# A change to a kernel

A Trainium2 kernel in raw Bass. Each change is traced through the code before it is run; then its result is given, and at the end why.

## The inputs

From the reference program:

~~~python
kernel_name = 'mk_decoder_postln_d2_seqx_r4_aec3b8'
~~~

The reference program's inputs, by name, type and shape:

~~~text
x: float32 [32, 128, 256]
ctx_1024: float32 [32, 128, 256]
mask_BxS2_bk0: bool [32, 128]
L0_attn_a_param: float32 [256]
L0_attn_w_in: float32 [8, 32, 32]
L0_attn_b_in: float32 [8, 32]
L0_attn_w_a: float32 [8, 32, 32]
L0_attn_b_a: float32 [8, 32]
L0_xattn_Wq: float32 [256, 256]
L0_xattn_Wk: float32 [256, 256]
L0_xattn_Wv: float32 [256, 256]
L0_ffn_wg: float32 [256, 8]
L0_ffn_w1: float32 [8, 256, 1024]
L0_ffn_b1: float32 [8, 1024]
L0_ffn_w2: float32 [8, 1024, 256]
L0_ffn_b2: float32 [8, 256]
L1_attn_wq: float32 [256, 2, 128]
L1_attn_wk: float32 [256, 2, 128]
L1_attn_wv: float32 [256, 2, 128]
L1_attn_wo: float32 [2, 128, 256]
L1_xattn_Wq: float32 [256, 256]
L1_xattn_bq: float32 [256]
L1_xattn_Wk: float32 [256, 256]
L1_xattn_bk: float32 [256]
L1_xattn_Wv: float32 [256, 256]
L1_xattn_bv: float32 [256]
L1_xattn_Wo: float32 [256, 256]
L1_xattn_bo: float32 [256]
L1_ffn_hasher_w: float32 [32, 256]
L1_ffn_keys: float32 [64, 32]
L1_ffn_values_down: float32 [64, 256, 32]
L1_ffn_values_up: float32 [64, 32, 256]
L1_ffn_scale: float32 [1]
~~~

## The kernel

This version passes the check below. Parts that the changes do not touch are left out, as marked.

~~~python
from contextlib import ExitStack
import numpy as np
import concourse.bass as bass
from concourse import mybir
F32 = mybir.dt.float32
BF16 = mybir.dt.bfloat16
F32R = mybir.dt.float32r
I32 = mybir.dt.int32
U8 = mybir.dt.uint8
ALU = mybir.AluOpType
ACT = mybir.ActivationFunctionType
AX = mybir.AxisListType.X
P = 128
B, S, D = 32, 128, 256
NC_ = D // P
UB = 2
T = UB * S
UNITS = B // UB
# ... lines 19 to 22 left out
SLOTS = E0 * CAP
# ... lines 24 to 84 left out
    def take(self, shape, rounded=None):
        n = int(np.prod(shape[1:]))
        if rounded:
            self.at = -(-self.at // 8) * 8
        assert self.at + n <= self.size, (self.at + n, self.size)
        self.at += n
        if rounded:
            return self.view(rounded, self.at - n, shape)
        return self.shaped(self.tile[:, self.at - n:self.at], shape)
# ... lines 94 to 104 left out
class Unit:
    def __init__(self, i, c, m=2):
        self.i, self.c, self.m = i, c, m
        self.fixed = isinstance(i, int)
    @property
    def n(self):
        return self.c if self.fixed else self.i * self.m + self.c
    def div(self, k):
        return self.c // k if self.fixed else self.i * (self.m // k) + self.c // k
    @property
    def p(self):
        return self.c % 2
    def back(self, k):
        return Unit(self.i, self.c - k, self.m)
    def at(self, k, count):
        u = self.back(k)
        return u if not u.fixed or 0 <= u.n < count else None
def only(eng):
    return type(mybir.ALL_ENGINES)([eng.engine])
def pipelined(eng, count, lag, step, unroll=2, peel=0, first=0, tail=None, hint=False):
    head = lag + 2
    head += (count - head) % unroll
    for t in range(first, head):
        step(Unit(0, t, unroll))
    with eng.bass.Fori(0, (count - head - peel) // unroll, engines=only(eng), hint_back_edge=hint) as i:
        for j in range(unroll):
            step(Unit(i, head + j, unroll))
    for t in range(count - peel, count + (lag if tail is None else tail)):
        step(Unit(0, t, unroll))
def done(eng, sem, u, per=1):
    if u.fixed and u.n < 0:
        return
    eng.wait_ge(sem, (u.n + 1) * per)
# ... lines 138 to 141 left out
def landed4(eng, sems, u, per=1):
    if u.fixed and u.n < 0:
        return
    eng.wait_ge(sems[u.c % 4], (u.div(4) + 1) * (16 * per))
def decoder(nc, a, where, out):
    ctx = ExitStack()
    with ctx:
# ... lines 149 to 151 left out
        def sem(name):
            in_use.append(nc.alloc_semaphore(name))
            return in_use[-1]
        def sem2(name):
            return [sem(name + "_0"), sem(name + "_1")]
        psum = ctx.enter_context(nc.psum_tensor("psum", [P, 8, 512], F32))
        def bank(k):
            return psum[:, k, :]
# ... lines 160 to 162 left out
        cF_d = nc.dram_tensor("cF_d", [UNITS, P, NC_ * T], F32, kind="Internal").ap()
# ... lines 164 to 166 left out
        kv_d = nc.dram_tensor("kv_d", [UNITS, P, 2, NC_ * T], F32, kind="Internal").ap()
# ... lines 168 to 180 left out
        w = {n: arena_w.take([P, NC_, D]) for n in
             ("L0_xattn_Wq", "L0_xattn_Wk", "L0_xattn_Wv", "L1_attn_wq", "L1_attn_wk", "L1_attn_wv",
              "L1_attn_wo", "L1_xattn_Wk", "L1_xattn_Wv")}
# ... lines 184 to 201 left out
        arena_x = Arena(nc, -(-nc.sbuf_base // 32) * 32, sb("arena_x", [P, ARENA_X]), ARENA_X)
# ... lines 203 to 231 left out
        for g, name in enumerate(("L0_attn_w_in", "L0_attn_w_a")):
            for h in range(D // BW):
                c, r = divmod(h, P // BW)
# ... lines 235 to 244 left out
        for name in ("L1_xattn_Wq", "L1_xattn_Wk", "L1_xattn_Wv", "L1_xattn_Wo"):
# ... lines 246 to 286 left out
        def setup_sync(sp):
            sp.dma_start(const[:, 0:P], a["constants"][:, 0:P]).then_inc(s_const, 16)
            sp.dma_start(A["x"][:, 0], x_u[0]).then_inc(a_in[0], 16)
            for dst, src in loads:
                sp.dma_start(dst, src).then_inc(s_const, 16)
            sp.wait_ge(s_zero, 1)
            for dst, src in diag[::2]:
                sp.dma_start(dst, src).then_inc(s_diag, 16)
        def setup_pool(pool):
# ... lines 296 to 299 left out
            for dst, src in tables_in:
                pool.dma_start(dst, src).then_inc(s_tables, 16)
            for dst, src in weights_in:
                pool.dma_start(dst, src).then_inc(s_weights, 16)
        def setup_scalar(act):
            act.wait_ge(s_zero, 1)
            for dst, src in diag[1::2]:
                act.dma_start(dst, src).then_inc(s_diag, 16)
# ... lines 308 to 353 left out
        def ln_bn(dve, u, src, stats, sems):
            for b in range(UB):
                ins = nc.vector.bn_stats(stats[:, b, 0:6], src[:, b, :])
# ... lines 357 to 367 left out
        def ln_stats(dve, u, src, stats, sems):
            ln_bn(dve, u, src, stats, sems)
            ln_moments(dve, u, stats, sems)
            ln_eps(dve, u, stats, sems)
        def ln_apply(dve, u, src, dst, stats, sems):
            s_st, s_ag, s_rs, s_out = sems
            done(dve, s_rs, u)
            for b in range(UB):
                ins = nc.vector.tensor_scalar(dst[:, b, :], src[:, b, :], stats[:, b, 6:7], stats[:, b, 8:9],
# ... lines 377 to 382 left out
        def to_feature(dst, src):
            for c in range(NC_):
                for b in range(UB):
                    ins = nc.tensor.transpose(dst[:, c * T + b * S:c * T + (b + 1) * S],
                                              src[:, b, c * P:(c + 1) * P], ident)
            return ins
        def project_features(dst, name, src):
            for m in range(NC_):
                for c in range(NC_):
                    ins = nc.tensor.matmul(dst[:, m * T:(m + 1) * T], w[name][:, c, m * P:(m + 1) * P],
                                           src[:, c, :], start=(c == 0), stop=(c == NC_ - 1))
            return ins
        def project_rows(dst, name, src):
            for b in range(UB):
                for c in range(NC_):
                    ins = nc.tensor.matmul(dst[:, b * D:(b + 1) * D], src[:, c, b * S:(b + 1) * S],
                                           w[name][:, c, :], start=(c == 0), stop=(c == NC_ - 1))
            return ins
# ... lines 401 to 408 left out
        def low_part(dst, src, high):
            return nc.vector.tensor_tensor(dst, src, high.bitcast(F32), ALU.subtract)
# ... lines 411 to 438 left out
        a_gate, a_k, a_v, a_q, a_score, a_ret, a_logit = (
# ... lines 440 to 450 left out
        def a_sync(sp):
            def step(t):
# ... lines 453 to 459 left out
                if u3:
                    done(sp, a_cF, u3)
                    sp.dma_start(cF_d[u3.n], A["cF"][:, u3.p].rearrange("p c t -> p (c t)")).then_inc(a_cst[u3.p], 16)
# ... lines 463 to 465 left out
                if t.fixed and t.n == 2:
                    for dst, src in late:
                        sp.dma_start(dst, src).then_inc(s_late, 16)
                if t.fixed and t.n == UNITS:
                    m_weights(sp, Unit(0, 0))
                    m_weights(sp, Unit(0, 2))
                if t.fixed and t.n == UNITS + 1:
                    for k in range(2):
                        landed(sp, a_cst, Unit(0, 2 + k))
                    for k in range(4):
                        kv_load(sp, Unit(0, k, 4))
            pipelined(sp, UNITS, A_LAG, step)
        def a_tensor(pe):
            pe.wait_ge(s_vec, 1)
            pe.wait_ge(s_mask, 1)
            def project(dst, name, src, par=False):
                for m in range(NC_):
                    for c in range(NC_):
                        ws = w[name][:, c, m::2] if par else w[name][:, c, m * P:(m + 1) * P]
                        ins = nc.tensor.matmul(dst[:, m * T:(m + 1) * T], ws, src[:, c, :],
                                               start=(c == 0), stop=(c == NC_ - 1))
                return ins
            def step(t):
# ... lines 489 to 526 left out
                if u3:
                    done(pe, a_cF, u3)
                    done(pe, a_kt, u3.back(1), 2)
                    project(bank(5), "L0_xattn_Wk", A["cF"][:, u3.p], par=True).then_inc(a_k, 1)
# ... lines 531 to 537 left out
                if u3:
# ... lines 539 to 541 left out
                    project(bank(4), "L0_xattn_Wq", A["r1"][:, u3.p], par=True).then_inc(a_q, 1)
# ... lines 543 to 555 left out
                if u3:
# ... lines 557 to 562 left out
                    ins.then_inc(a_v, 1)
# ... lines 564 to 572 left out
                if t.fixed and t.n == UNITS + A_LAG - 2:
# ... lines 574 to 576 left out
                    kv_project(pe, Unit(0, 0, 4))
            pipelined(pe, UNITS, A_LAG, step)
        def a_scalar(act):
            act.wait_ge(s_setup, N_DECAY)
            act.wait_ge(a_init, 2)
            def step(t):
# ... lines 583 to 614 left out
                if u5:
                    done(act, aT_x2, u5)
                    done(act, a_logit, u5.back(2))
                    nc.scalar.activation(A["x2F"][:, u5.p], chunks(bank(0)), ACT.Copy).then_inc(a_x2F, 1)
                if u3:
                    done(act, aT_r1, u3)
                    done(act, a_r2, u3.back(2))
                    nc.scalar.activation(A["rT"][:, u3.p], seqs(bank(1)), ACT.Copy).then_inc(a_rT, 1)
                if u5:
                    done(act, a_logit, u5)
                    nc.scalar.activation(logits[:, bass.ds(u5.n * UB, UB), :],
                                         bank(7)[:, 256:256 + UB * E0].rearrange("p (b e) -> p b e", e=E0),
                                         ACT.Copy).then_inc(a_lg, 1)
                if u3:
                    done(act, a_v, u3)
                    done(act, a_ret, u3.back(2))
                    nc.scalar.activation(A["v"][:, u3.p], seqs(bank(6)), ACT.Copy).then_inc(a_vs, 1)
                if u2:
                    done(act, aT_c, u2)
                    done(act, a_v, u2.back(2))
                    landed(act, a_cst, u2.back(2))
                    nc.scalar.activation(A["cF"][:, u2.p], chunks(bank(3)), ACT.Copy).then_inc(a_cF, 1)
                if u0:
                    done(act, aT_x, u0)
                    done(act, a_r1, u0.back(2))
                    nc.scalar.activation(A["xF"][:, u0.p], chunks(bank(2)), ACT.Copy).then_inc(a_xF, 1)
            pipelined(act, UNITS, A_LAG, step)
        def a_vector(dve):
            def bc(name, n):
                return table(name)[:, None, :].broadcast_to([P, n, S])
            def xpos(src, cos, sin, t1, t2, s_t):
                q = src.rearrange("p (c b s) -> p c b s", c=NC_, b=UB)
                nc.vector.tensor_tensor(t1.rearrange("p c (b s) -> p (c b) s", b=UB),
                                        src.rearrange("p (n s) -> p n s", s=S), bc(cos, NC_ * UB),
# ... lines 649 to 652 left out
            def step(t):
# ... lines 654 to 688 left out
                if u3:
                    done(dve, a_k, u3)
# ... lines 691 to 709 left out
                if u3:
                    done(dve, a_q, u3)
# ... lines 712 to 729 left out
        def a_gpsimd(pool):
            def step(t):
# ... lines 732 to 744 left out
                if u2:
                    done(pool, a_h, u2)
                    done(pool, aT_r1, u2.back(2))
                    done(pool, a_q, u2.back(2))
# ... lines 749 to 774 left out
        KV = {"kv": arena_x.take([P, 4, 2, NC_ * T])}
# ... lines 776 to 789 left out
        KV["cF"] = arena_y.take([P, 4, NC_, T])
# ... lines 791 to 795 left out
        def r_vector(dve):
# ... lines 797 to 803 left out
            def first_max(src, m, oh):
                then(nc.vector.tensor_reduce(m, src, AX, ALU.max))
                then(nc.vector.tensor_tensor(R["eq"], src, over_e(m), ALU.is_equal))
# ... lines 807 to 848 left out
                                        ALU.is_equal).then_inc(r_oh, 1)
                then(nc.vector.tensor_tensor(R["block_id"][:, at, :],
                                             flat["slot2"][:, at, None].broadcast_to([P, n, NB + 1]),
                                             table("block")[:, None, :].broadcast_to([P, n, NB + 1]), ALU.is_ge))
                first = (part * n) % B
                nc.vector.tensor_tensor(R["block_id"][:, at, :], R["block_id"][:, at, :],
                                        table("token")[:, first:first + n, None].broadcast_to([P, n, NB + 1]),
                                        ALU.mult).then_inc(r_oh, 1)
            dve.wait_ge(m_w[0], 32)
            for j in range(M_BEFORE):
                split_piece(dve, Unit(0, 0), 0, j)
            dve.wait_ge(r_sums, 1)
            then(nc.vector.tensor_copy(R["sums"], bank(6)[:, 0:NB + 1]))
            nc.vector.tensor_tensor(slot_row[:, :], R["sums"][:, 0:NB], R["sums"][:, 1:NB + 1],
                                    ALU.subtract).then_inc(r_rows, 1)
        def r_scalar(act):
            act.wait_ge(r_v, RV_GAP)
            nc.scalar.activation(R["ex"], R["m2"], ACT.Exp).then_inc(r_ex, 1)
        def r_ranks(pe):
            pe.wait_ge(r_v, RV_ONEHOT)
            oh = R["oh"].rearrange("p c b e -> p (c b e)")
            nc.tensor.matmul(bank(0), table("before"), oh, start=True, stop=True)
            nc.tensor.matmul(bank(1), table("ones"), oh, start=True, stop=True).then_inc(r_rank, 1)
        def r_slot_rows(pe, part):
            pe.wait_ge(r_oh, 2 * (part + 1))
            n = KB // R_PARTS
            for k in range(part * n, (part + 1) * n):
                ins = nc.tensor.matmul(bank(6)[:, 0:NB + 1], R["lane_oh"][:, k, :], R["block_id"][:, k, :],
                                       start=(k == 0), stop=(k == KB - 1))
            if part == R_PARTS - 1:
# ... lines 879 to 885 stand in the diff
        def kv_project(pe, u):
            landed4(pe, kv_in, u)
            done(pe, kv_s, u.back(2), 2)
            project_features(bank(2 + 2 * u.p), "L1_xattn_Wk", KV["cF"][:, u.c % 4])
            project_rows(bank(3 + 2 * u.p), "L1_xattn_Wv", KV["cF"][:, u.c % 4]).then_inc(kv_p, 1)
        def kv_tensor(pe):
            for s, per in ((a_dec, 1), (a_vs, 1), (a_qr, 1), (a_qp, 2), (a_kt, 2), (a_r2, 1), (a_sc, 1),
                           (a_rT, 1), (a_x2F, 1), (a_lg, 1)):
                pe.wait_ge(s, UNITS * per)
            for n in range(1, KV_FIRST):
                kv_project(pe, Unit(0, n, 4))
                if n == 1:
                    r_ranks(pe)
                if n == 5:
                    r_slot_rows(pe, 0)
                if n == 6:
                    r_slot_rows(pe, 1)
                if n == 7:
                    r_slot_rows(pe, 2)
                    r_slot_rows(pe, 3)
        def kv_scalar(act):
            def step(u):
                done(act, kv_p, u)
                landed4(act, kv_st, u.back(4))
                nc.scalar.activation(KV["kv"][:, u.c % 4, 0], bank(2 + 2 * u.p), ACT.Copy).then_inc(kv_s, 1)
                nc.scalar.activation(KV["kv"][:, u.c % 4, 1], bank(3 + 2 * u.p), ACT.Copy).then_inc(kv_s, 1)
            for n in range(KV_FIRST):
                step(Unit(0, n, 4))
        def r_sync(sp):
            sp.wait_ge(s_setup, N_SETUP)
            for k in range(2):
                sp.wait_ge(a_cst[k], 16 * per_parity)
            sp.wait_ge(a_lg, UNITS)
            def step(t):
                u0, u2 = t.at(0, KV_FIRST), t.at(2, KV_FIRST)
                if u0 and u0.n >= 4:
                    kv_load(sp, u0)
                if u2:
                    done(sp, kv_s, u2, 2)
# ... lines 925 to 930 stand in the diff
        add("tensor", kv_tensor)
        add("sync", r_sync)
        MT = 512
        MS = MT // P
        TILES = SLOTS // MT
        HC = HID0 // P
        M = {}
        arena_y.reset()
        arena_x.reset()
        M["x"] = arena_x.take([P, 2, MS, D])
        M["y"] = arena_x.take([P, 2, MS, D])
        M["hr"] = arena_x.take([P, 4, MT])
        M["xF"] = arena_x.take([P, 2, 2, NC_, MT], "m_xF_parts")
        M["h"] = arena_x.take([P, 2, HC, MT], "m_h_parts")
        WN = NC_ * HID0
        M["w"] = arena_y.take([P, 2, 2, WN])
        M["w_high"] = arena_y.view("m_w_high", 0, [P, 2, 2, WN])
        M["w1_low"] = arena_y.take([P, 2, WN], "m_w1_low")
        M["w2_low"] = arena_x.take([P, 2, WN], "m_w2_low")
        M["piece"] = arena_y.take([P, WN // 4], "m_piece")
        b1_e = sb("b1_e", [P, 2, HC])
        m_w, m_b1 = sem2("m_w"), sem("m_b1")
        m_in, m_T, m_xh, m_xF = sem2("m_in"), sem("m_T"), sem("m_xh"), sem("m_xF")
        m_hp, m_hs, m_hh, m_hl, m_yp, m_y = (sem("m_" + n) for n in ("hp", "hs", "hh", "hl", "yp", "y"))
        m_wa, m_wb, m_ws = sem("m_wa"), sem("m_wb"), sem("m_ws")
        m_st = sem2("m_st")
        y_t = y_d.rearrange("(n q p) d -> n p q d", p=P, q=MS)
        w1_e = a["L0_ffn_w1"].rearrange("e (c p) h -> e p c h", p=P)
        w2_e = a["L0_ffn_w2"].rearrange("e (c p) d -> e p c d", p=P)
        PIECES, PW = 4, WN // 4
        def m_weights(sp, v):
            buf = (v.c // 2) % 2
            sp.dma_start(M["w"][:, buf, 0].rearrange("p (c h) -> p c h", c=NC_), w1_e[v.div(2)]).then_inc(m_w[buf], 16)
            sp.dma_start(M["w"][:, buf, 1].rearrange("p (c d) -> p c d", c=HC), w2_e[v.div(2)]).then_inc(m_w[buf], 16)
        def m_gpsimd(pool):
# ... lines 966 to 968 left out
            for n in range(TILES):
                u = Unit(0, n)
# ... lines 971 to 977 left out
        def m_sync(sp):
            def step(t):
                v = t.back(-2)
                if t.c % 2 == 0 and not (t.fixed and not 2 <= t.n < TILES - 2):
                    done(sp, m_yp, t.back(1))
                    m_weights(sp, v)
                u = t.at(2, TILES)
# ... lines 985 to 987 left out
            pipelined(sp, TILES, 2, step, unroll=4, peel=4)
        def m_tensor(pe):
            pe.wait_ge(kv_s, 2 * KV_FIRST)
            def step(t):
                u = t.at(1, TILES)
                if t.fixed and t.n == 1:
                    for k in range(4):
                        pe.wait_ge(kv_st[k], 16 * ((KV_FIRST + 3 - k) // 4))
                if u:
                    wb = (u.c // 2) % 2
                    w1 = [x.rearrange("p (c h) -> p c h", c=NC_) for x in (M["w_high"][:, wb, 0], M["w1_low"][:, wb])]
                    w2 = [x.rearrange("p (c d) -> p c d", c=HC) for x in (M["w_high"][:, wb, 1], M["w2_low"][:, wb])]
                    pe.wait_ge(m_ws, (u.div(2) + 1) * 2 * PIECES)
                    done(pe, m_xF, u, 2)
                    for m in range(HC):
                        if m >= 4:
                            pe.wait_ge(m_hh, u.n * HC + m - 3)
                        else:
                            done(pe, m_hh, u.back(1), HC)
                        for c in range(NC_):
                            ins = matmul_split(bank(2 + m % 4), [x[:, c, m * P:(m + 1) * P] for x in w1],
                                               [M["xF"][:, u.p, k, c, :] for k in range(2)], c == 0, c == NC_ - 1)
                        ins.then_inc(m_hp, 1)
                u0 = t.at(0, TILES)
                if u0:
                    landed(pe, m_in, u0, MS)
                    done(pe, m_xF, u0.back(1), 2)
                    for c in range(NC_):
                        for q in range(MS):
                            ins = nc.tensor.transpose(bank(c)[:, q * P:(q + 1) * P],
                                                      M["x"][:, u0.p, q, c * P:(c + 1) * P], ident)
                    ins.then_inc(m_T, 1)
                if u:
                    done(pe, m_y, u.back(1), 2)
                    for m in range(HC):
                        pe.wait_ge(m_hl, u.n * HC + (m + 1))
                        for q in range(MS):
                            ins = matmul_split(bank(6 + q // 2)[:, (q % 2) * D:(q % 2 + 1) * D],
                                               [M["h"][:, k, m, q * P:(q + 1) * P] for k in range(2)],
# ... lines 1027 to 1032 stand in the diff
                if u:
                    if u.c % 2 == 0:
                        act.wait_ge(m_b1, u.div(2) + 1)
                    for m in range(HC):
                        if m >= 4:
                            act.wait_ge(m_hl, u.n * HC + m - 3)
                        else:
                            done(act, m_hl, u.back(1), HC)
                        act.wait_ge(m_hp, u.n * HC + (m + 1))
                        nc.scalar.activation(M["hr"][:, m % 4, :], bank(2 + m % 4), ACT.Relu,
                                             bias=b1_e[:, (u.c // 2) % 2, m:m + 1]).then_inc(m_hs, 1)
                        if m == 0:
                            done(act, m_yp, u.back(1))
                        nc.scalar.activation(M["h"][:, 0, m, :], bank(2 + m % 4), ACT.Relu,
                                             bias=b1_e[:, (u.c // 2) % 2, m:m + 1]).then_inc(m_hh, 1)
                u0 = t.at(0, TILES)
                if u0:
                    done(act, m_T, u0)
                    done(act, m_hp, u0.back(2), HC)
                    for c in range(NC_):
                        nc.scalar.activation(M["xF"][:, u0.p, 0, c, :], bank(c), ACT.Copy).then_inc(m_xh, 1)
            pipelined(act, TILES, 1, step, unroll=4, peel=4)
        M_BEFORE = 4
        def split_piece(dve, v, which, k):
            buf, n = (v.c // 2) % 2, v.div(2) * (2 * PIECES) + (which * PIECES + k)
            at = slice(k * PW, (k + 1) * PW)
            low = (M["w1_low"], M["w2_low"])[which][:, buf, at]
            if not (v.fixed and n == 0):
                dve.wait_ge(m_ws, n)
            nc.vector.tensor_copy(M["piece"], M["w"][:, buf, which, at]).then_inc(m_wa, 1)
# ... lines 1063 to 1066 left out
        def m_vector(dve):
            def step(t):
                u = t.at(1, TILES)
                if u:
                    v = u.back(-2)
                    more = not (v.fixed and v.n >= TILES)
                    if u.c % 2 == 0:
                        done(dve, m_hs, u.back(3), HC)
                        nc.vector.tensor_scalar(b1_e[:, (u.c // 2) % 2, :],
                                                vec[:, bass.ds(u.div(2) * HC + V_B1, HC)], 0.0, None,
                                                ALU.add).then_inc(m_b1, 1)
                    for m in range(HC):
                        if m == 0:
                            done(dve, m_yp, u.back(1))
                        dve.wait_ge(m_hh, u.n * HC + (m + 1))
# ... lines 1082 to 1086 left out
                u0 = t.at(0, TILES)
                if u0:
                    done(dve, m_hp, u0.back(2), HC)
# ... lines 1090 to 1099 left out
            for k in range(M_BEFORE, 2 * PIECES):
                split_piece(dve, Unit(0, 0), k // PIECES, k % PIECES)
            pipelined(dve, TILES, 1, step, unroll=4, peel=4)
# ... lines 1103 to 1107 left out
        def m_end(sp):
            for k in range(2):
                sp.wait_ge(m_st[k], 16 * (TILES // 2))
# ... lines 1111 to 1114 left out
        for n in ("x2", "v", "x4"):
            C[n] = arena_y.take([P, 2, UB, D])
        C["x3"] = arena_y.take([P, 4, UB, D])
        C["y"] = arena_y.take([P, 2, TOP0, UB, D])
        C["x3F"] = arena_y.take([P, NC_, T])
        C["q"] = arena_y.take([P, 2, H1, T])
        C["k"] = arena_y.take([P, H1, T])
        C["t2q"] = arena_y.take([P, H1, T])
        C["t2k"] = arena_y.take([P, H1, T])
        C["e"] = arena_y.take([P, 2, UB * H1, S])
        C["pT"] = arena_y.take([P, UB * H1, S])
        C["oF"] = arena_y.take([P, H1, T])
        C["r"] = arena_y.take([P, UB, D])
        C["r4"] = arena_y.take([P, UB, D])
        C["mx"] = arena_y.take([P, UB * H1])
        C["sum"] = arena_y.take([P, 2, UB * H1])
        C["less"] = arena_y.take([P, UB * H1])
        C["rec"] = arena_y.take([P, UB * H1])
        c_idx_t = sb("c_idx_t", [P, 2, TOP0, UB], I32)
        C_st3, C_st4 = sb("C_st3", [P, UB, 12]), sb("C_st4", [P, UB, 12])
        c_in, c_y, c_st = sem2("c_in"), sem2("c_y"), sem2("c_st")
        c_idx, c_mix, c_x3T, c_q, c_k, c_v, c_S, c_pT, c_o, c_wo = (
            sem("c_" + n) for n in ("idx", "mix", "x3T", "q", "k", "v", "S", "pT", "o", "wo"))
        c_x3F, c_q2, c_k2, c_vs, c_ex, c_pTs, c_os = (
            sem("c_" + n) for n in ("x3F", "q2", "k2", "vs", "ex", "pTs", "os"))
        c_qt, c_qr, c_kt, c_kr, c_mx, c_sub, c_sum, c_p, c_r4 = (
            sem("c_" + n) for n in ("qt", "qr", "kt", "kr", "mx", "sub", "sum", "p", "r4"))
        ln3 = [sem("ln3_" + n) for n in ("st", "ag", "rs", "out")]
        ln4 = [sem("ln4_" + n) for n in ("st", "ag", "rs", "out")]
        c_x3, c_x4 = ln3[3], ln4[3]
# ... lines 1145 to 1188 stand in the diff
                    for k in range(4):
                        sp.wait_ge(kr_st[k], 16 * ((KV_REST + 3 - k) // 4))
                    for k in range(E_EARLY):
                        e_load(sp, Unit(0, k, 4))
            pipelined(sp, UNITS, C_LAG, step, unroll=4)
        def ln_shift(dve, u, stats, sems):
            done(dve, sems[0], u, 2)
            done(dve, sems[2], u.back(1), 2)
            nc.vector.tensor_scalar(stats[:, :, 9:10], stats[:, :, 7:8], LN_EPS, None, ALU.add)
            nc.vector.tensor_scalar(stats[:, :, 10:11], stats[:, :, 6:7], -1.0, None, ALU.mult).then_inc(sems[1], 1)
        def root_and_shift(pool, u, stats, sems):
            done(pool, sems[1], u)
            done(pool, sems[3], u.back(1))
            nc.gpsimd.tensor_tensor(stats[:, :, 8:9], stats[:, :, 9:10], minus_half[:, :, :], ALU.pow).then_inc(sems[2], 1)
            pool.wait_ge(sems[2], u.n * 2 + 1)
            nc.gpsimd.tensor_tensor(stats[:, :, 11:12], stats[:, :, 10:11], stats[:, :, 8:9],
                                    ALU.mult).then_inc(sems[2], 1)
        def ln_result(act, u, src, dst, stats, sems):
            done(act, sems[2], u, 2)
            for b in range(UB):
                ins = nc.scalar.activation(dst[:, b, :], src[:, b, :], ACT.Identity, scale=stats[:, b, 8:9],
                                           bias=stats[:, b, 11:12])
            ins.then_inc(sems[3], 1)
        def c_gpsimd(pool):
            def rope_sum(u, dst, t2, s_t, s_r):
                done(pool, s_t, u)
                nc.gpsimd.tensor_tensor(dst[0:64], dst[0:64], t2[0:64], ALU.add).then_inc(s_r, 1)
            def gather(u, kb):
                k, b = divmod(kb, UB)
                nc.gpsimd.indirect_dma_start(
                    out=C["y"][:, u.p, k, b, :], out_offset=None, in_=y_d,
                    in_offset=bass.IndirectOffsetOnAxis(ap=c_idx_t[:, u.p, k, b:b + 1], axis=0),
                    ).then_inc(c_y[u.p], 16)
            def step(t):
                u, u0, u1, u4 = t.at(0, UNITS), t.at(1, UNITS), t.at(2, UNITS), t.at(5, UNITS)
                if u4:
                    root_and_shift(pool, u4, C_st4, ln4)
                if u:
                    landed(pool, c_y, u.back(2), 4)
                    nc.gpsimd.tensor_copy(c_idx_t[:, u.p], slot_g[:, :, bass.ds(u.n * UB, UB)]).then_inc(c_idx, 1)
                    done(pool, c_idx, u)
                    carry(pool, 2)
                    done(pool, c_mix, u.back(2), 2)
                    carry(pool, 3)
                    gather(u, 0)
                if u0:
                    root_and_shift(pool, u0, C_st3, ln3)
                if u:
                    for kb in range(1, TOP0 * UB):
                        gather(u, kb)
                if u1:
                    rope_sum(u1, C["q"][:, u1.p], C["t2q"], c_qt, c_qr)
                    rope_sum(u1, C["k"], C["t2k"], c_kt, c_kr)
                if t.fixed and t.n == UNITS + 3:
                    e_prepare(pool, Unit(0, 0, 4))
            pipelined(pool, UNITS, C_LAG, step, unroll=4)
# ... lines 1245 to 1251 stand in the diff
                for h in range(H1):
                    for c in range(NC_):
                        ins = nc.tensor.matmul(bank(k)[:, h * T:(h + 1) * T], w[name][:, c, h * P:(h + 1) * P],
                                               C["x3F"][:, c, :], start=(c == 0), stop=(c == NC_ - 1))
# ... lines 1256 to 1265 stand in the diff
                    for n in range(UB * H1):
                        ins = nc.tensor.transpose(bank(5)[:, n * S:(n + 1) * S], C["e"][:, u3.p, n, :], ident)
                    ins.then_inc(c_pT, 1)
                if u1:
                    done(pe, c_x3F, u1)
                    project(u1, 1, "L1_attn_wq", c_q, (c_qt, c_q2))
                if u2:
                    done(pe, c_qr, u2)
                    done(pe, c_kr, u2)
# ... lines 1275 to 1280 stand in the diff
                    for b in range(UB):
                        for h in range(H1):
                            n = b * H1 + h
                            ins = nc.tensor.matmul(bank(4)[:, n * S:(n + 1) * S],
                                                   C["q"][:, u2.p, h, b * S:(b + 1) * S],
                                                   C["k"][:, h, b * S:(b + 1) * S], start=False,
                                                   stop=(n == UB * H1 - 1), skip_group_check=True)
# ... lines 1288 to 1299 stand in the diff
                                                   C["v"][:, u3.p, b, h * P:(h + 1) * P],
                                                   C["pT"][:, b * H1 + h, :], start=True, stop=True)
                    ins.then_inc(c_o, 1)
                if u1:
                    done(pe, c_vs, u1.back(1))
                    for b in range(UB):
                        for c in range(NC_):
                            ins = nc.tensor.matmul(bank(3)[:, b * D:(b + 1) * D], C["x3F"][:, c, b * S:(b + 1) * S],
                                                   w["L1_attn_wv"][:, c, :], start=(c == 0), stop=(c == NC_ - 1))
                    ins.then_inc(c_v, 1)
                if u3:
                    done(pe, c_r4, u3.back(1))
                    done(pe, c_os, u3)
                    for b in range(UB):
                        for h in range(H1):
                            ins = nc.tensor.matmul(bank(7)[:, b * D:(b + 1) * D], C["oF"][:, h, b * S:(b + 1) * S],
                                                   w["L1_attn_wo"][:, h, :], start=(h == 0), stop=(h == H1 - 1))
                    ins.then_inc(c_wo, 1)
                if t.fixed and t.n == UNITS + 2:
# ... lines 1319 to 1331 stand in the diff
                    nc.scalar.activation(C["pT"], heads(bank(5)), ACT.Copy).then_inc(c_pTs, 1)
                if u4:
                    landed(act, c_st, u4.back(2))
                    ln_result(act, u4, C["r4"], C["x4"][:, u4.p], C_st4, ln4)
                if u1:
                    done(act, c_q, u1)
# ... lines 1338 to 1343 stand in the diff
                if u3:
                    done(act, c_o, u3)
                    done(act, c_wo, u3.back(1))
                    nc.scalar.activation(C["oF"], chunks(bank(6)), ACT.Copy).then_inc(c_os, 1)
                if u2:
                    done(act, c_sub, u2)
                    done(act, c_pT, u2.back(2))
                    done(act, c_sum, u2.back(2))
                    for n in range(UB * H1):
                        ins = nc.scalar.activation(C["e"][:, u2.p, n, :], heads(bank(4))[:, n, :], ACT.Exp,
                                                   scale=1.0 / P, bias=C["less"][:, n:n + 1],
                                                   accum_out=C["sum"][:, u2.p, n:n + 1])
                    ins.then_inc(c_ex, 1)
                if t.fixed and t.n == UNITS + 2:
                    e_take_turned(act, Unit(0, 0, 4), 0)
                if u1:
                    done(act, c_k, u1)
                    done(act, c_S, u1.back(1))
                    nc.scalar.activation(C["k"][64:P], bank(2)[64:P, :].rearrange("p (h t) -> p h t", h=H1),
                                         ACT.Copy).then_inc(c_k2, 1)
                if u2:
                    done(act, c_sum, u2)
                    for n in range(UB * H1):
                        ins = nc.scalar.activation(C["e"][:, u2.p, n, :], C["e"][:, u2.p, n, :], ACT.Copy,
                                                   scale=C["rec"][:, n:n + 1])
                    ins.then_inc(c_p, 1)
                if u1:
                    done(act, c_v, u1)
                    done(act, c_o, u1.back(2))
                    nc.scalar.activation(C["v"][:, u1.p], seqs(bank(3)), ACT.Copy).then_inc(c_vs, 1)
                if t.fixed and t.n == UNITS + 2:
                    e_take_query(act, Unit(0, 0, 4), 1)
                if t.fixed and t.n == UNITS + 3:
                    e_keys(act, Unit(0, 0, 4))
            pipelined(act, UNITS, C_LAG, step, unroll=4)
        def c_vector(dve):
            def rope_products(src, dst, t2, s_t):
                s3 = heads(src)
# ... lines 1382 to 1393 left out
            def step(t):
# ... lines 1395 to 1434 left out
                if t.fixed and t.n == UNITS + 2:
                    for k in range(4):
                        dve.wait_ge(kr_st[k], 16 * ((KV_REST + 3 - k) // 4))
# ... lines 1438 to 1487 left out
        def e_load(sp, u):
# ... lines 1489 to 1494 left out
            sp.dma_start(X["kv"][:, u.p], kv_d[u.n]).then_inc(x_in[u.p], 16)
# ... lines 1496 to 1498 left out
        def e_sync(sp):
            def step(t):
# ... lines 1501 to 1510 left out
                if t.fixed and t.n == UNITS - 1:
                    d_load(sp, Unit(0, 0, 4))
                    d_load(sp, Unit(0, 1, 4))
            pipelined(sp, UNITS, E_LAG, step, unroll=4, peel=4, tail=E_TAIL)
            e_store(sp, Unit(0, UNITS - 2, 4))
            for part, per in ((x_ks, 4), (x_vs, 1), (x_q, 1), (x_mask, 1), (x_xb, 1)):
                sp.wait_ge(part, UNITS * per)
            d_spread(sp, Unit(0, 0, 4), None)
# ... lines 1519 to 1555 left out
        def e_query(pe, u, k):
            done(pe, x_xF, u)
            project_features(bank(k), "L1_xattn_Wq", X["x4F"]).then_inc(x_q, 1)
        def e_take_turned(act, u, k):
            done(act, x_xT, u)
            done(act, x_q, u.back(1))
            nc.scalar.activation(X["x4F"], chunks(bank(k)), ACT.Copy).then_inc(x_xF, 1)
# ... lines 1563 to 1577 left out
        def e_output(pe, u):
            seq_done(pe, x_at, u, 1)
            project_rows(bank(6), "L1_xattn_Wo", X["aF"][:, u.p]).then_inc(x_wo, 1)
        D0, D1 = Unit(0, 0, 4), Unit(0, 1, 4)
# ... lines 1582 to 1701 left out
        def e_scalar(act):
# ... lines 1703 to 1708 left out
            def less_rows(u, b):
                seq_done(act, x_mxT, u, b)
                seq_done(act, x_less, u.back(1), b, 2)
                nc.scalar.activation(X["mT"][:, b, :], bank(3)[:, 0:P], ACT.Copy).then_inc(x_mT, 1)
# ... lines 1713 to 1896 left out
        def d_piece(act, which, k):
# ... lines 1898 to 1901 left out
            nc.scalar.activation(K["piece"], K["v"][:, which, piece_at(k)], ACT.Copy).then_inc(d_va, 1)
# ... lines 1903 to 1908 left out
        def d_piece_high(act, which, k):
            n = which * SL + k
            act.wait_ge(d_vb, n + 1)
            nc.scalar.activation(K["v_high"][:, which, piece_at(k)], K["piece"].bitcast(F32),
                                 ACT.Copy).then_inc(d_vs, 1)
# ... lines 1914 to 1939 left out
        def d_sync(sp):
            def step(t):
# ... lines 1942 to 1944 left out
                if t.fixed and t.n == 2:
                    e_store(sp, Unit(0, UNITS - 1, 4))
# ... lines 1947 to 1954 left out
        def d_gpsimd(pool):
            def step(t):
                u2, u3 = t.at(2, UNITS), t.at(3, UNITS)
                for s in range(SL):
# ... lines 1959 to 1963 left out
                    if s == 1 and t.fixed and t.n == 2:
                        rstd(pool, Unit(0, UNITS - 1, 4), X_st, ln5)
# ... lines 1966 to 1996 left out
        def d_tensor(pe):
# ... lines 1998 to 2000 left out
            def up(u, s):
# ... lines 2002 to 2004 left out
                if u.fixed and u.n == 1 and s == 0:
                    seq_done(pe, x_at, Unit(0, UNITS - 1), 1)
# ... lines 2007 to 2014 left out
            def step(t):
                u0, u1, u2, u3 = (t.at(k, UNITS) for k in range(4))
                for s in range(SL):
                    if u2:
# ... lines 2019 to 2021 left out
                        if u2.fixed and u2.n == 0 and s == 2:
                            seq_done(pe, x_ex, Unit(0, UNITS - 1), 1, 2)
# ... lines 2024 to 2037 left out
                    if s == 1 and t.fixed and t.n == 2:
                        e_output(pe, Unit(0, UNITS - 1, 4))
# ... lines 2040 to 2048 left out
        def d_take_turned(act, u, k):
# ... lines 2050 to 2052 left out
            nc.scalar.activation(K["x5F"][:, u.p], chunks(bank(k)), ACT.Copy).then_inc(d_xF, 1)
        def d_take_hash(act, u, k):
            done(act, d_h, u)
            done(act, d_sim, u.back(1))
            nc.scalar.activation(K["hF"], bank(k)[0:PD, 0:T], ACT.Copy).then_inc(d_hF, 1)
        def d_take_similar(act, u):
            done(act, d_sim, u)
            done(act, d_top, u.back(1), N_TOP)
            nc.scalar.activation(K["sim"], bank(1)[:, T:T + UB * NE1].rearrange("p (b e) -> p b e", b=UB),
                                 ACT.Copy).then_inc(d_sims, 1)
# ... lines 2063 to 2065 left out
        def d_high_x5(act, u):
            done(act, d_xF, u)
            slice_done(act, d_z, u.back(2), SL - 1)
            nc.scalar.activation(K["x5P"][:, u.p, 0], K["x5F"][:, u.p], ACT.Copy).then_inc(d_xh, 1)
        def d_take_weights(act, u):
            done(act, d_wTp, u)
            done(act, d_wst, u.back(1), 32)
            nc.scalar.activation(K["wT"], bank(1)[:, T + S:T + 2 * S], ACT.Copy).then_inc(d_wT, 1)
        def d_scalar(act):
            def high(u, s):
                slice_done(act, d_g, u, s)
                slice_done(act, d_up, u, s - 4)
                nc.scalar.activation(K["gP"][:, s % 4, 0], K["g"][:, s % 2], ACT.Copy).then_inc(d_gh, 1)
# ... lines 2079 to 2157 left out
        def d_vector(dve):
            def step(t):
                u1, u2, u3 = t.at(1, UNITS), t.at(2, UNITS), t.at(3, UNITS)
                for s in range(SL):
# ... lines 2162 to 2174 left out
                    if s == 1 and t.fixed and t.n == 2:
                        e_residual(dve, Unit(0, UNITS - 1, 4))
                    if s == 2 and t.fixed and t.n == 2:
                        e_result(dve, Unit(0, UNITS - 1, 4))
# ... lines 2179 to 2218 left out
~~~

## The check

Each version is built for the chip and then run in the instruction-level simulator with its race detector on. The run must end, and the outputs must be finite and agree with the reference within bounds. A version can fail by a data race, a semaphore race, a deadlock, NaN or inf, wrong values, a read of memory that it has not written, or a refusal by the build. The simulator fills memory that was never written with NaN and refuses most reads of bytes that still belong to an earlier tile.

## Change 1, to the kernel above

~~~diff
--- before.py
+++ after.py
@@ -879,7 +879,9 @@
                 ins.then_inc(r_sums, 1)
         kv_in, kv_st = ([sem(f"{n}_{k}") for k in range(4)] for n in ("kv_in", "kv_st"))
         kv_p, kv_s = sem("kv_p"), sem("kv_s")
-        KV_FIRST = 9
+        KV_FIRST, KV_KEPT = 9, 3
+        cF_kept = [w["L0_xattn_W" + n] for n in ("q", "k", "v")]
+        kv_kept = sem("kv_kept")
         def kv_load(sp, u):
             done(sp, kv_p, u.back(4))
             sp.dma_start(KV["cF"][:, u.c % 4].rearrange("p c t -> p (c t)"), cF_d[u.n]).then_inc(kv_in[u.c % 4], 16)
@@ -925,6 +927,10 @@
                     sp.dma_start(kv_d[u2.n], KV["kv"][:, u2.c % 4]).then_inc(kv_st[u2.c % 4], 16)
             for n in range(KV_FIRST + 2):
                 step(Unit(0, n, 4))
+            for s in (a_q, a_k, a_v):
+                sp.wait_ge(s, UNITS)
+            for k in range(KV_KEPT):
+                sp.dma_start(cF_kept[k].rearrange("p c t -> p (c t)"), cF_d[KV_FIRST + k]).then_inc(kv_kept, 16)
         add("vector", r_vector)
         add("scalar", r_scalar)
         add("scalar", kv_scalar)
@@ -1027,6 +1033,11 @@
                                                [x[:, m, :] for x in w2], m == 0 and q % 2 == 0, m == HC - 1)
                     ins.then_inc(m_yp, 1)
             pipelined(pe, TILES, 1, step, unroll=4, peel=4)
+            pe.wait_ge(kv_kept, 16 * KV_KEPT)
+            pe.wait_ge(m_hh, TILES * HC)
+            project_features(bank(2), "L1_xattn_Wk", cF_kept[0])
+            project_rows(bank(3), "L1_xattn_Wv", cF_kept[0])
+            project_features(bank(4), "L1_xattn_Wk", cF_kept[1])
         def m_scalar(act):
             def step(t):
                 u = t.at(1, TILES)
@@ -1145,44 +1156,56 @@
         C_LAG = 5
         KV_REST = UNITS - KV_FIRST
         arena_x.reset(9216)
-        KV["cF_rest"] = arena_x.take([P, KV_REST, NC_, T])
+        KV["cF_rest"] = arena_x.take([P, KV_REST - KV_KEPT, NC_, T])
         arena_x.reset(13312)
         KV["kv_rest"] = arena_x.take([P, 4, 2, NC_ * T])
-        kr_in, kr_st = [sem(f"kr_in_{k}") for k in range(KV_REST)], [sem(f"kr_st_{k}") for k in range(4)]
+        kr_in, kr_st = [sem(f"kr_in_{k}") for k in range(KV_REST - KV_KEPT)], [sem(f"kr_st_{k}") for k in range(4)]
         kr_p, kr_s = sem("kr_p"), sem("kr_s")
         def kv_rest_load(sp, k):
-            sp.dma_start(KV["cF_rest"][:, k].rearrange("p c t -> p (c t)"),
-                         cF_d[KV_FIRST + k]).then_inc(kr_in[k], 16)
-        def kv_rest_tensor(pe):
-            for k in range(KV_REST):
-                pe.wait_ge(kr_in[k], 16)
-                done(pe, kr_s, Unit(0, k - 2), 2)
-                project_features(bank(4 + 2 * (k % 2)), "L1_xattn_Wk", KV["cF_rest"][:, k])
-                project_rows(bank(5 + 2 * (k % 2)), "L1_xattn_Wv", KV["cF_rest"][:, k]).then_inc(kr_p, 1)
-            pe.wait_ge(kr_s, 2 * KV_REST)
-        def kv_rest_scalar(act):
-            for k in range(KV_REST):
-                act.wait_ge(kr_p, k + 1)
-                landed4(act, kr_st, Unit(0, k - 4, 4))
-                for j in range(2):
-                    nc.scalar.activation(KV["kv_rest"][:, k % 4, j], bank(4 + 2 * (k % 2) + j),
-                                         ACT.Copy).then_inc(kr_s, 1)
-                act.wait_ge(kr_s, 2 * (k + 1))
-                act.dma_start(kv_d[KV_FIRST + k], KV["kv_rest"][:, k % 4]).then_inc(kr_st[k % 4], 16)
+            sp.dma_start(KV["cF_rest"][:, k - KV_KEPT].rearrange("p c t -> p (c t)"),
+                         cF_d[KV_FIRST + k]).then_inc(kr_in[k - KV_KEPT], 16)
+        HALF_BANK = (2, 3, 4, 5, 6, 7, 4, 5, 6, 7, 5, 6, 7, 6)
+        HALVES_MADE = 3
+        def kv_rest_tensor(pe, *halves):
+            for n in halves:
+                k, j = divmod(n, 2)
+                if k >= KV_KEPT:
+                    pe.wait_ge(kr_in[k - KV_KEPT], 16)
+                    src = KV["cF_rest"][:, k - KV_KEPT]
+                else:
+                    src = cF_kept[k]
+                if HALF_BANK[n] in HALF_BANK[:n]:
+                    pe.wait_ge(kr_s, max(m for m in range(n) if HALF_BANK[m] == HALF_BANK[n]) + 1)
+                if j == 0:
+                    ins = project_features(bank(HALF_BANK[n]), "L1_xattn_Wk", src)
+                else:
+                    ins = project_rows(bank(HALF_BANK[n]), "L1_xattn_Wv", src)
+                ins.then_inc(kr_p, 1)
+        def kv_rest_scalar(act, *halves):
+            for n in halves:
+                k, j = divmod(n, 2)
+                if n >= HALVES_MADE:
+                    act.wait_ge(kr_p, n + 1 - HALVES_MADE)
+                if j == 0:
+                    landed4(act, kr_st, Unit(0, k - 4, 4))
+                nc.scalar.activation(KV["kv_rest"][:, k % 4, j], bank(HALF_BANK[n]), ACT.Copy).then_inc(kr_s, 1)
+                if j == 1:
+                    act.wait_ge(kr_s, n + 1)
+                    act.dma_start(kv_d[KV_FIRST + k], KV["kv_rest"][:, k % 4]).then_inc(kr_st[k % 4], 16)
         def c_sync(sp):
             def step(t):
-                if t.fixed and t.n < 2:
-                    for k in ((0, 1), range(2, KV_REST))[t.n]:
-                        kv_rest_load(sp, k)
                 u = t.at(0, UNITS)
                 if u:
                     done(sp, c_mix, u.back(2), 2)
                     sp.dma_start(C["x2"][:, u.p], x2_u[u.n]).then_inc(c_in[u.p], 16)
+                if t.fixed and t.n == 1:
+                    for k in range(KV_KEPT, KV_REST):
+                        kv_rest_load(sp, k)
                 u = t.at(5, UNITS)
                 if u:
                     done(sp, c_x4, u)
                     sp.dma_start(x4_u[u.n], C["x4"][:, u.p]).then_inc(c_st[u.p], 16)
-                if t.fixed and t.n == 0:
+                if t.fixed and t.n == 2:
                     sp.dma_start(X["mask_u8"], a["mask"].rearrange("(a b) s -> a (b s)", a=1)
                                  .broadcast_to([P, B * S])).then_inc(x_mask_in, 16)
                 if t.fixed and t.n == UNITS:
@@ -1245,7 +1268,7 @@
         def heads(ap):
             return ap.rearrange("p (n s) -> p n s", s=S)
         def c_tensor(pe):
-            kv_rest_tensor(pe)
+            kv_rest_tensor(pe, 3, 4, 5)
             def project(u, k, name, s_out, read):
                 for r in read:
                     done(pe, r, u.back(1))
@@ -1256,10 +1279,18 @@
                 ins.then_inc(s_out, 1)
             def step(t):
                 u1, u2, u3 = (t.at(k, UNITS) for k in (2, 3, 4))
+                if t.fixed and t.n == 3:
+                    kv_rest_tensor(pe, 8, 9)
+                if t.fixed and t.n == 4:
+                    kv_rest_tensor(pe, 10, 11)
                 if u1:
                     done(pe, c_x3, u1)
                     done(pe, c_x3F, u1.back(1))
                     to_feature(bank(0), C["x3"][:, u1.c % 4]).then_inc(c_x3T, 1)
+                if t.fixed and t.n == 2:
+                    kv_rest_tensor(pe, 6, 7)
+                if t.fixed and t.n == 4:
+                    kv_rest_tensor(pe, 12)
                 if u3:
                     done(pe, c_p, u3)
                     done(pe, c_pTs, u3.back(1))
@@ -1275,6 +1306,8 @@
                     done(pe, c_q2, u2)
                     done(pe, c_k2, u2)
                     done(pe, c_ex, u2.back(1))
+                    if t.fixed and t.n == 3:
+                        pe.wait_ge(kr_s, 7)
                     nc.tensor.matmul(bank(4), ident_bf[:, :],
                                      causal_bf[:, None, :].broadcast_to([P, UB * H1, S]), start=True, stop=False,
                                      skip_group_check=True)
@@ -1288,12 +1321,16 @@
                     ins.then_inc(c_S, 1)
                 if t.fixed and t.n == UNITS + 2:
                     e_turn(pe, Unit(0, 0, 4), 0)
+                if t.fixed and t.n == 4:
+                    kv_rest_tensor(pe, 13)
                 if u1:
                     project(u1, 2, "L1_attn_wk", c_k, (c_kt, c_k2))
                 if u3:
                     done(pe, c_pTs, u3)
                     done(pe, c_vs, u3)
                     done(pe, c_os, u3.back(1))
+                    if t.fixed and t.n == 4:
+                        pe.wait_ge(kr_s, 2 * KV_REST)
                     for b in range(UB):
                         for h in range(H1):
                             ins = nc.tensor.matmul(bank(6)[:, h * T + b * S:h * T + (b + 1) * S],
@@ -1319,13 +1356,21 @@
                     e_query(pe, Unit(0, 0, 4), 1)
             pipelined(pe, UNITS, C_LAG, step, unroll=4)
         def c_scalar(act):
-            kv_rest_scalar(act)
+            kv_rest_scalar(act, *range(6))
             def step(t):
                 u0, u1, u2, u3, u4 = (t.at(k, UNITS) for k in (1, 2, 3, 4, 5))
+                if t.fixed and t.n == 3:
+                    kv_rest_scalar(act, 8, 9)
+                if t.fixed and t.n == 4:
+                    kv_rest_scalar(act, 10, 11)
                 if u1:
                     done(act, c_x3T, u1)
                     done(act, c_v, u1.back(1))
                     nc.scalar.activation(C["x3F"], chunks(bank(0)), ACT.Copy).then_inc(c_x3F, 1)
+                if t.fixed and t.n == 2:
+                    kv_rest_scalar(act, 6, 7)
+                if t.fixed and t.n == 4:
+                    kv_rest_scalar(act, 12)
                 if u3:
                     done(act, c_pT, u3)
                     done(act, c_o, u3.back(1))
@@ -1338,6 +1383,8 @@
                     done(act, c_S, u1.back(2))
                     nc.scalar.activation(C["q"][64:P, u1.p], bank(1)[64:P, :].rearrange("p (h t) -> p h t", h=H1),
                                          ACT.Copy).then_inc(c_q2, 1)
+                if t.fixed and t.n == 4:
+                    kv_rest_scalar(act, 13)
                 if u0:
                     done(act, c_r4, u0.back(4))
                     ln_result(act, u0, C["r"], C["x3"][:, u0.c % 4], C_st3, ln3)
~~~

### Trace

**Step 1. Hunks in order.**
- 879: KV_KEPT = 3. `cF_kept` names the slots of L0_xattn_Wq, Wk and Wv. New semaphore `kv_kept`.
- 925: r_sync waits a_q, a_k, a_v, then loads cF_d[9..11] into those slots.
- 1027: m_tensor's tail writes banks 2, 3, 4 (halves 0, 1, 2) without an increment.
- 1145: cF_rest shrinks to 4 units, loads move to t = 1, and halves are listed in HALF_BANK. The fence `kr_s, 2 * KV_REST` at the start is removed. The mask load moves to t = 2.
- 1245 to 1319: c_tensor runs halves 3-5 up front, 6,7 at t=2, 8,9 at t=3, and 10,11,12,13 at t=4. Waits kr_s ≥ 7 (before bank 4) and kr_s ≥ 14 (before bank 6) are added.
- 1319, 1338: c_scalar drains the halves at matching places.

**Step 2. The kept loads.** The slots are `[P, NC_, D]` = [128, 2, 256], and cF needs [128, 2, T] with T = 2*128 = 256, so each row is 512 elements. Could a projection still read the old weights? `project(bank(4), "L0_xattn_Wq", ...)` increments a_q, Wk increments a_k, and the last block a_v, once per unit. `sp.wait_ge(s, UNITS)` therefore follows all 16 reads of each. The source cF_d[9..11] was stored under a_cst, and r_sync opens with `sp.wait_ge(a_cst[k], 16 * per_parity)`. PE waits `kv_kept, 16 * KV_KEPT` = 48, the full sum of three DMAs, so a mixed partial count cannot release it. Other users of arena_w in omitted lines cannot be checked.

**Step 3. The tail of m_tensor.** Banks 2, 3, 4 were last read by the Relu activations. The second activation on each bank increments m_hh, and `pe.wait_ge(m_hh, TILES * HC)` comes after all of them. The operands are ordinary matmul operands of the same form as KV["cF"].

**Step 4. Who tells ScalarE that halves 0-2 exist?** kv_rest_scalar skips the kr_p wait for n < 3. The phase boundary (lines 1111-1114) is omitted. The old c-phase gather reads y_d after only its own c_idx and `carry` waits, which points to a boundary synchronising engines, but no printed line proves it. This stays open and the verdict does not lean on it.

**Step 5. Counts.** PE increments kr_p from half 3 on, so half n gives n - 2. ScalarE waits n + 1 - 3 = n - 2: half 3 waits 1, half 10 waits 8, half 13 waits 11. They agree. kr_s gains 1 per half, giving 14 = 2 * KV_REST at the end. Stores go out at j == 1 after `kr_s, n + 1`. Slot k % 4 is reused at k = 4, 5, 6 after landed4 on k = 0, 1, 2, which is 16 on kr_st[0], [1], [2]. kr_in has indices 0..3 for k = 3..6. cF_rest takes 4 * 512 = 2048 words from 9216, ending at 11264, below 13312.

**Step 6. Bank reuse among halves.** HALF_BANK by index: 0:2, 1:3, 2:4, 3:5, 4:6, 5:7, 6:4, 7:5, 8:6, 9:7, 10:5, 11:6, 12:7, 13:6. The waits are half 6: 3; half 7: 4; half 8: 5; half 9: 6; half 10: 8; half 11: 9; half 12: 10; half 13: 12. Each covers the previous half in its own bank.

**Step 7. Bank reuse between halves and attention work.** pipelined gives head = 7 + (16 - 7) % 4 = 8, so t = 0..7 are fixed and every special case runs.
- t = 2: half 7 has waited kr_s ≥ 4, so halves 0 and 1 are read before project writes bank 2 and the v matmul writes bank 3.
- t = 3: scores go into bank 4. Half 6 was its last occupant, and `pe.wait_ge(kr_s, 7)` covers it.
- t = 4: the output goes to bank 6 and wo to bank 7, after `pe.wait_ge(kr_s, 2 * KV_REST)`.
- t = 4: the transposes of u3 = unit 0 go into bank 5. Its last occupant is half 10, whose read makes kr_s 11. Which wait covers that?

**Step 8. Bank 5 at t = 4 on PE.** The order is half 10 (waits kr_s ≥ 8, writes bank 5), half 11 (≥ 9, bank 6), to_feature of unit 2, half 12 (≥ 10, bank 7), then `done(pe, c_p, u3)`, `done(pe, c_pTs, u3.back(1))` (unit -1, skipped) and `nc.tensor.transpose(bank(5)[:, n * S:(n + 1) * S], ...)`. The largest kr_s wait is 10, reached when half 9 has been read. Half 10 is not included.

**Step 9. Does another semaphore imply it?** ScalarE reads half 10 in `kv_rest_scalar(act, 10, 11)` at the start of its t = 4. c_p for unit 0 is incremented in its t = 3, where u2 = t.at(3) is unit 0. c_x3 for unit 2 comes from `ln_result(act, u0, ...)` with u0 = t.at(1), also t = 3. c_x3F for unit 1 comes from u1 = t.at(2), t = 3 as well. All precede the read of half 10. ScalarE's c_x3F of unit 2, which would follow it, is waited on by PE only later, before project. The kr_s ≥ 12 of half 13 also comes after the transposes. So nothing orders ScalarE's read of bank 5 before PE's transposes.

**Step 10. Consequence.** ScalarE may still be reading K features of unit 14 from bank 5 while TensorE overwrites them. The Trainium skill's PSUM page states that TensorE writing a bank while ScalarE reads the same bank and quadrant raises a collision and gives wrong data. Both accesses cover all partitions. Likely timing may separate them, as halves 11 and 12 lie between, but no wait does.

**Step 11. Hang check.** At t = 2, 3 and 4 each PE wait on kr_s names a read that ScalarE reaches earlier. Half 13 is written before PE's wait for 14, and ScalarE drains it after c_q2 of unit 2, whose c_q PE issues before half 13. No cycle appears.

**Step 12. Weighing.** Kept loads, counts, slots and most bank hand-overs close. The bank 5 hand-over from half 10 to the transposes of unit 0 has no ordering edge on any path through printed lines. The race detector should report it before values matter. The phase boundary of step 4 would be a second fault of the same kind if absent. Forecast: a data race on PSUM bank 5.

Verdict before the run: it fails with a data race (chance of passing: 8 in 100).

### Result

The version failed with a data race.

~~~text
PsumBankConflict: PSUM bank conflict (core 0): PE WRITE(psum) and the earlier Activation READ(psum) both use PSUM bank 5, partitions 0-31, and nothing orders them: the earlier instruction is Activation instruction #612 and engine PE is only synchronized with Activation instructions through #610.
Prior Instruction I-13893 : ACT Activation wait:S[kr_st_1]>=16 out=[dt.float32@arena_x_set+14336:[[23168, 128], [1, 512]]] in=[dt.float32@psum_set+2560:[[4096, 128], [1, 512]], 0, 1, 0] func=ActivationFunctionType.Copy  update:S[kr_s]++1
Current Instruction I-7238 :  PE Matmult wait:S[c_p]>=1 out=[dt.float32@psum_set+2560:[[4096, 128], [1, 128]]] in=[dt.float32@arena_w_set:[[10104, 128], [1, 128]], dt.float32@arena_y_set+10240:[[14464, 128], [1, 128]]] start_tensor_calc=True stop_tensor_calc=True is_transpose=True tile_size=(128, 128) tile_position=(0, 0) 
~~~

## Trying a fix

Steps 8 and 9 of the trace found this fault. The read of `arena_x_set+14336` is half 10 (slot 1, waiting on `kr_st_1`), Activation #612; the `c_p` >= 1 transpose into `psum_set+2560`, bank 5, has Activation order only through #610. It needs `kr_s` >= 11.

~~~diff
--- before.py
+++ after.py
@@ -1292,4 +1292,5 @@
                 if t.fixed and t.n == 4:
                     kv_rest_tensor(pe, 12)
+                    pe.wait_ge(kr_s, 11)
                 if u3:
                     done(pe, c_p, u3)
~~~

ScalarE's read of half 10 raises `kr_s` to 11, so the transposes now follow it. ScalarE reaches that read at the start of its t = 4 and needs only `kr_p` >= 8 and an earlier store, so no cycle arises. Banks 2, 3, 4, 6 and 7 have covering waits already. What remains is a second fault in left-out lines, such as another user of the kept slots or of the mask's place. Chance of passing: 85 in 100.

The patched version passed the check.

The run confirms that `pe.wait_ge(kr_s, 11)` orders the pair and brings no deadlock or second fault in the simulator; the patched version was not run on a chip. It cures the fault and keeps the whole change, giving up only the freedom of TensorE to start these transposes before ScalarE has read half 10. The wait could also stand inside `if u3:` under `t.fixed and t.n == 4`, before the transposes.

## Why change 1 failed

Two engines must be ordered per PSUM bank and quadrant. The rule comes from the message and the Trainium skill's PSUM page, which reports an error and wrong data when such accesses overlap, so a chip can meet this fault too; whether the two accesses overlap there in time was not run. Before the change, `pe.wait_ge(kr_s, 2 * KV_REST)` put every kv read before the first step.

The trace in hindsight. The forecast was right, and steps 8 and 9 decided it.

Step 4 has one false phrase, "after only its own c_idx and `carry` waits": the gather is also preceded by `landed(pool, c_y, u.back(2), 4)` and `done(pool, c_mix, u.back(2), 2)`. Both are skipped for units 0 and 1, and `carry` itself is no wait, so the first gather, on which the inference about the boundary rests, follows only its own `c_idx` wait. The doubt about halves 0-2 rested on left-out lines. The patched version has the same boundary and the same skipped `kr_p` wait, and the check found no race there. Step 2's doubt about other users of arena_w is settled likewise, for the simulator only. The counts in steps 5 to 7 recount correctly, and the passing run fits step 11's finding of no cycle.

To carry over. When one fence over several PSUM banks is split into per-bank waits, find for each bank the last kv read before its first new writer, including writers outside the moved block, and compare its semaphore value with the largest value that writer's engine has waited for. If that value is too small, an order carried by another semaphore, which the reading engine raises on a later compute instruction and the writer's engine waits for before its write, serves as well.
